# Field rows regrouped into 64 low, 128 high and 8 tail, with single mixed buffers, four output slots, finer weight loads and a new load and store schedule

A Trainium2 kernel in raw Bass, reviewed for correctness before it was run.

## The reference

~~~python
import numpy as np
import jax
import jax.numpy as jnp
def _softmax(x, axis=-1):
    return jax.nn.softmax(x, axis=axis)
def _gelu(x):
    return jax.nn.gelu(x, approximate=True)
def _silu(x):
    return jax.nn.silu(x)
def _sigmoid(x):
    return jax.nn.sigmoid(x)
def _layernorm(x, axis=-1, eps=1e-05):
    m = jnp.mean(x, axis=axis, keepdims=True)
    v = jnp.var(x, axis=axis, keepdims=True)
    return (x - m) / jnp.sqrt(v + eps)
def _scatter_add(tgt, idx, src, axis=0):
    return tgt.at[idx].add(src)
def _segment_sum(src, seg, n):
    return jax.ops.segment_sum(src, seg, n)
kernel_name = 'mk_rec_standalone_d1_rec_r8_c248be'
def setup_inputs(seed: int=0):
    np.random.seed(seed)
    _w = jnp.asarray
    def _rec_inputs():
        import jax
        import jax.numpy as jnp
        _rk = jax.random.key(seed)
        r_feature = -0.0002422 + 0.999987 * jax.random.normal(jax.random.fold_in(_rk, 1), (512, 200, 64), jnp.float32)
        return r_feature
    r_feature = _rec_inputs()
    def _L0_rec_setup():
        import jax, jax.numpy as jnp
        import numpy as np
        B, F, E = (256, 200, 64)
        key = jax.random.key(seed)
        k1, k2 = jax.random.split(key)
        feature = jax.random.normal(k1, (B, F, E), dtype=jnp.float32)
        weight = 0.01 * jax.random.normal(k2, (F, E, E), dtype=jnp.float32)
        return {'feature': feature, 'weight': weight}
    _L0_rec_all = _L0_rec_setup()
    _L0_rec_in = {k: v for k, v in _L0_rec_all.items() if k in ('weight',)}
    del _L0_rec_all
    return {'r_feature': r_feature, 'L0_rec_weight': _L0_rec_in['weight']}
def reference(r_feature, L0_rec_weight):
    import jax
    import jax.numpy as jnp
    def _L0_rec_ref(feature, weight):
        import jax, jax.numpy as jnp
        import numpy as np
        B, F, E = (256, 200, 64)
        bilinear = jnp.einsum('bie,ied->bid', feature, weight)
        out = jnp.einsum('bid,bjd->bij', bilinear, feature)
        return out
    y = _L0_rec_ref(r_feature, L0_rec_weight)
    return y
_drawn_inputs = setup_inputs
def setup_inputs(seed=0):
    import zlib
    import numpy as np
    out = dict(_drawn_inputs(seed))
    spreads = {}
    factors = {}
    for name, (base, spread) in spreads.items():
        noise = np.random.default_rng([zlib.crc32(name.encode()), seed]).standard_normal(out[name].shape)
        drawn = base * np.exp(spread * noise) if base else spread * noise
        out[name] = jnp.asarray(drawn.astype(out[name].dtype))
    for name, factor in factors.items():
        out[name] = (out[name] * factor).astype(out[name].dtype)
    return out
~~~

## The kernel before

This version passed the check below.

~~~python
import concourse.bass as bass
from concourse import mybir
F32 = mybir.dt.float32
BATCH, FIELDS, EMB = 512, 200, 64
GROUPS = 4
HALVES = 2
QUADS = BATCH // GROUPS // 4
HALF_SAMPLES = 2 * QUADS
CHUNK, CHUNKS = 64, 3
TAIL, TAIL_FIRST, TAIL_TILE = 8, 192, 32
PART = FIELDS // 2
PIECES = 8
PIECE_QUADS = QUADS // PIECES
PART0_LOADS = 8
BANK = 512
BANK_PAIRS = 4
BANK_FIELDS = BANK // HALF_SAMPLES
MIX_FIELDS = 2 * BANK_FIELDS
MIX_UNITS = CHUNK // MIX_FIELDS
TILES = QUADS // 4
MIX_AFTER = (1, 3, 5, 6)
TAIL_MIX_AFTER = 6
LAST_WAITED = MIX_AFTER[(PART - CHUNK) // MIX_FIELDS]
TAIL_AFTER = (2, 4)
SLOTS = 6
STRIPS = 2
STRIP_STORES = STRIPS * 16
W_PIECES = ((0, CHUNK), (CHUNK, 2 * CHUNK), (2 * CHUNK, FIELDS))
def half_rows(h):
    return slice(h * EMB, (h + 1) * EMB)
def next_chunk(g, c):
    return (g, c + 1) if c + 1 < CHUNKS else (g + 1, 0)
def walk(score, tail, mix, tail_mix):
    n = 0
    for m in range(MIX_UNITS):
        mix(n, 0, 0, m)
        n += 1
    for g in range(GROUPS):
        for c in range(CHUNKS):
            for t in range(TILES):
                for u in range(2):
                    score(n, g, c, t, u)
                    n += 1
                if c == 1 and t in TAIL_AFTER:
                    tail(n, g, TAIL_AFTER.index(t))
                    n += 1
                to, chunk = next_chunk(g, c)
                if t in MIX_AFTER and to < GROUPS:
                    mix(n, to, chunk, MIX_AFTER.index(t))
                    n += 1
                if c == 0 and t == TAIL_MIX_AFTER:
                    tail_mix(n, g)
                    n += 1
def count_copies():
    copies, readers, number, tiles = [], [], {}, []
    def add(n, act, dve, banks, *key):
        a, d = copies[-1] if copies else (0, 0)
        copies.append((a + act, d + dve))
        readers.append(banks)
        number[key] = n
    def score(n, g, c, t, u):
        add(n, u == 0, u == 1, ((u,), (u,)), "score", g, c, t, u)
        if u == 1:
            tiles.append(("score", g, c, t))
    def tail(n, g, e):
        add(n, e == 0, e == 1, ((e,), (e,)), "tail", g, e)
        if e == 1:
            tiles.append(("tail", g))
    def mix(n, g, c, m):
        add(n, 1 if m % 2 == 0 else 2, 2 if m % 2 == 0 else 1, ((m % 2,), (1 - m % 2,)), "mix", g, c, m)
    def tail_mix(n, g):
        add(n, 1, 1, ((0, 1), ()), "tail_mix", g)
    walk(score, tail, mix, tail_mix)
    return copies, readers, number, tiles
COPIES, READERS, NUMBER, OUT_TILES = count_copies()
TILE_OF = {tile: k for k, tile in enumerate(OUT_TILES)}
def build(nc, x, weight, out, out_tail):
    sb = lambda name, shape: nc.alloc_sbuf_tensor(name, shape, F32)
    w_sb = sb("w_sb", [128, FIELDS, EMB])
    x_sb = sb("x_sb", [128, 3, QUADS, PART, 2])
    mixed = sb("mixed", [128, 2, QUADS, CHUNK, 2])
    tails = sb("tails", [128, QUADS, 2 * TAIL_TILE // (2 * TAIL), HALVES, TAIL])
    tile = sb("tile", [128, SLOTS, 2, HALVES, 2 * FIELDS])
    psum = nc.alloc_psum_tensor("psum", [128, 2 * BANK_PAIRS, BANK], F32)
    sem = nc.alloc_semaphore
    zeroed = sem("zeroed")
    w_loaded = [sem(f"w_loaded{n}") for n in range(len(W_PIECES))]
    part0_loaded = [sem(f"part0_loaded{b}") for b in range(2)]
    part1_loaded = [sem(f"part1_loaded{p}") for p in range(PIECES)]
    unit_ready = sem("unit_ready")
    copied = [sem("copied_act"), sem("copied_dve")]
    slot_out = [sem(f"slot_out{s}") for s in range(SLOTS)]
    def load_part0(eng, g, n):
        size = QUADS // PART0_LOADS
        quads = slice(n * size, (n + 1) * size)
        eng.dma_start(x_sb[:, 2 * (g % 2), quads], x[g, 0, :, quads]).then_inc(part0_loaded[g % 2], 16)
    def load_part1(eng, g, p):
        quads = slice(p * PIECE_QUADS, (p + 1) * PIECE_QUADS)
        eng.dma_start(x_sb[:, 1, quads], x[g, 1, :, quads]).then_inc(part1_loaded[p], 16)
    with nc.Block() as block:
        @block.sync
        def _(sp):
            def load_w(n):
                a, b = W_PIECES[n]
                sp.dma_start(w_sb[:, a:b, :], weight[:, a:b, :]).then_inc(w_loaded[n], 16)
            for n in range(PART0_LOADS):
                load_part0(sp, 0, n)
            load_w(0)
            for p in range(PIECES):
                load_part1(sp, 0, p)
            load_w(1)
            load_w(2)
            for k, (kind, g, *rest) in enumerate(OUT_TILES):
                to = out_tail[g] if kind == "tail" else out[g, rest[0], rest[1]]
                for e in range(2):
                    n = NUMBER[("tail", g, e) if kind == "tail" else ("score", g, *rest, e)]
                    sp.wait_ge(copied[e], COPIES[n][e])
                for i in range(STRIPS):
                    sp.dma_start(to[i::STRIPS], tile[i::STRIPS, k % SLOTS]).then_inc(slot_out[k % SLOTS], 16)
                if kind == "score" and g + 1 < GROUPS:
                    c, t = rest
                    if c == 0:
                        load_part0(sp, g + 1, t)
                    if c == CHUNKS - 1:
                        load_part1(sp, g + 1, t)
            for s in range(SLOTS):
                sp.wait_ge(slot_out[s], STRIP_STORES * len(range(s, len(OUT_TILES), SLOTS)))
        @block.gpsimd
        def _(pool):
            nc.gpsimd.memset(tails[:], 0.0).then_inc(zeroed, 1)
        @block.tensor
        def _(pe):
            def wait_bank(n, b):
                old = n - BANK_PAIRS
                if old >= 0:
                    for e in READERS[old][b]:
                        if b == 0 or e not in READERS[old][0]:
                            pe.wait_ge(copied[e], COPIES[old][e])
            def wait_copies(n):
                for e in range(2):
                    pe.wait_ge(copied[e], COPIES[n][e])
            def wait_part0(g):
                pe.wait_ge(part0_loaded[g % 2], 16 * PART0_LOADS * (g // 2 + 1))
            def wait_part1(g, p):
                pe.wait_ge(part1_loaded[p], 16 * (g + 1))
            def x_field(g, h, field):
                part = 1 if field >= PART else 2 * (g % 2)
                return x_sb[half_rows(h), part, :, field % PART, :]
            def x_sample(g, h, quad, pair):
                return x_sb[half_rows(h), g % 2:g % 2 + 2, quad, :, pair]
            def mix(n, g, c, m):
                first = c * CHUNK + m * MIX_FIELDS
                if c == 0 and m == 0:
                    wait_part0(g)
                if g == 0 and m == 0:
                    pe.wait_ge(w_loaded[c], 16)
                if first <= PART < first + MIX_FIELDS:
                    for p in range(MIX_AFTER[m] + 1, PIECES):
                        wait_part1(g, p)
                bank = n % BANK_PAIRS * 2
                for r in range(BANK_FIELDS):
                    for swap in range(2):
                        field = first + swap * BANK_FIELDS + r
                        if r == 0:
                            wait_bank(n, swap)
                        for h in range(HALVES):
                            last = nc.tensor.matmul(
                                psum[half_rows(h ^ swap), bank + swap, r * HALF_SAMPLES:(r + 1) * HALF_SAMPLES],
                                w_sb[half_rows(h), field, :], x_field(g, h, field), start=True, stop=True)
                last.then_inc(unit_ready, 1)
            def tail_mix(n, g):
                wait_bank(n, 0)
                if g == 0:
                    pe.wait_ge(w_loaded[CHUNKS - 1], 16)
                for r in range(TAIL):
                    for h in range(HALVES):
                        last = nc.tensor.matmul(
                            psum[half_rows(h), n % BANK_PAIRS * 2, r * HALF_SAMPLES:(r + 1) * HALF_SAMPLES],
                            w_sb[half_rows(h), TAIL_FIRST + r, :], x_field(g, h, TAIL_FIRST + r),
                            start=True, stop=True)
                last.then_inc(unit_ready, 1)
            def score(n, g, c, t, u):
                if t == 0 and u == 0:
                    wait_copies(NUMBER["mix", g, c, MIX_UNITS - 1])
                if c == 0 and u == 0 and t <= LAST_WAITED:
                    wait_part1(g, t)
                for a in range(2):
                    quad = 4 * t + 2 * u + a
                    for pair in range(2):
                        for h in range(HALVES):
                            if a == 0 and pair == 0:
                                wait_bank(n, h)
                            last = nc.tensor.matmul(
                                psum[half_rows(pair), n % BANK_PAIRS * 2 + h, a * FIELDS:(a + 1) * FIELDS],
                                mixed[half_rows(h), (CHUNKS * g + c) % 2, quad, :, pair],
                                x_sample(g, h, quad, pair), start=True, stop=True)
                last.then_inc(unit_ready, 1)
            def tail(n, g, e):
                if e == 0:
                    pe.wait_ge(zeroed, 1)
                    wait_copies(NUMBER["tail_mix", g])
                for half_unit in range(2):
                    wait_bank(n, half_unit)
                    for piece in range(2):
                        for pair in range(2):
                            for column in range(4):
                                quad = 16 * e + 8 * half_unit + 4 * piece + column
                                weights = tails[:, quad].rearrange("p b h r -> p (b h r)")
                                last = nc.tensor.matmul(
                                    psum[column * TAIL_TILE:(column + 1) * TAIL_TILE,
                                         n % BANK_PAIRS * 2 + half_unit, piece * FIELDS:(piece + 1) * FIELDS],
                                    weights[:, pair * TAIL_TILE:(pair + 1) * TAIL_TILE],
                                    x_sb[:, g % 2:g % 2 + 2, quad, :, pair], start=pair == 0, stop=pair == 1)
                last.then_inc(unit_ready, 1)
            walk(score, tail, mix, tail_mix)
        def copies(eng, copy, engine):
            def copy_tile(n, k):
                if k >= SLOTS:
                    eng.wait_ge(slot_out[k % SLOTS], STRIP_STORES * (k // SLOTS))
                bank = n % BANK_PAIRS * 2
                copy(tile[:, k % SLOTS, engine], psum[:, bank:bank + 2, 0:2 * FIELDS]).then_inc(copied[engine], 1)
            def score(n, g, c, t, u):
                if u == engine:
                    eng.wait_ge(unit_ready, n + 1)
                    copy_tile(n, TILE_OF["score", g, c, t])
            def tail(n, g, e):
                if e == engine:
                    eng.wait_ge(unit_ready, n + 1)
                    copy_tile(n, TILE_OF["tail", g])
            def mix(n, g, c, m):
                eng.wait_ge(unit_ready, n + 1)
                swap = (m + engine) % 2
                source = psum[:, n % BANK_PAIRS * 2 + swap, :].rearrange(
                    "p (r q s) -> p q r s", r=BANK_FIELDS, q=QUADS)
                first = m * MIX_FIELDS + swap * BANK_FIELDS
                to = mixed[:, (CHUNKS * g + c) % 2, :, first:first + BANK_FIELDS, :]
                if swap:
                    for h in range(HALVES):
                        copy(to[half_rows(h)], source[half_rows(1 - h)]).then_inc(copied[engine], 1)
                else:
                    copy(to, source).then_inc(copied[engine], 1)
            def tail_mix(n, g):
                eng.wait_ge(unit_ready, n + 1)
                eng.wait_ge(zeroed, 1)
                source = psum[half_rows(engine), n % BANK_PAIRS * 2, :].rearrange(
                    "p (r q b) -> p q b r", r=TAIL, q=QUADS)
                copy(tails[half_rows(engine), :, 0:4:3, engine, :], source).then_inc(copied[engine], 1)
            walk(score, tail, mix, tail_mix)
        @block.scalar
        def _(act):
            copies(act, nc.scalar.copy, 0)
        @block.vector
        def _(dve):
            copies(dve, nc.vector.tensor_copy, 1)
def kernel(r_feature, L0_rec_weight):
    import numpy as np
    import concourse.bacc as bacc
    from concourse.bass_utils import run_bass_kernel_spmd
    x = np.asarray(r_feature).reshape(GROUPS, HALVES, QUADS, 2, 2, PART, EMB)
    x = np.ascontiguousarray(x.transpose(0, 4, 1, 6, 2, 5, 3)).reshape(GROUPS, 2, HALVES * EMB, QUADS, PART, 2)
    w = np.asarray(L0_rec_weight).transpose(1, 0, 2)
    w = np.ascontiguousarray(np.concatenate([w, w], axis=0))
    nc = bacc.Bacc("TRN2", target_bir_lowering=False, num_devices=1)
    args = [nc.dram_tensor("x_dram", x.shape, F32, kind="ExternalInput").ap(),
            nc.dram_tensor("w_dram", w.shape, F32, kind="ExternalInput").ap()]
    shapes = {"out_dram": (GROUPS, CHUNKS, TILES, 128, 2, HALVES, 2 * FIELDS),
              "out_tail_dram": (GROUPS, 128, 2, HALVES, 2 * FIELDS)}
    args += [nc.dram_tensor(n, s, F32, kind="ExternalOutput").ap() for n, s in shapes.items()]
    build(nc, *args)
    r = run_bass_kernel_spmd(nc, [{"x_dram": x, "w_dram": w}], core_ids=[0]).results[0]
    rows = r["out_dram"].reshape(GROUPS, CHUNKS, TILES, 2, CHUNK, 2, HALVES, 2, FIELDS)
    rows = rows.transpose(0, 6, 2, 5, 7, 3, 1, 4, 8).reshape(GROUPS, HALVES, HALF_SAMPLES, TAIL_FIRST, FIELDS)
    tail = r["out_tail_dram"].reshape(GROUPS, 4, 2, HALVES, TAIL, 2, 2, 2, FIELDS)
    tail = tail.transpose(0, 3, 5, 6, 7, 1, 2, 4, 8).reshape(GROUPS, HALVES, HALF_SAMPLES, TAIL, FIELDS)
    whole = np.concatenate([rows, tail], axis=3)
    whole[1::2] = np.concatenate([whole[1::2, ..., PART:], whole[1::2, ..., :PART]], axis=-1)
    return whole.reshape(BATCH, FIELDS, FIELDS)
~~~

## The change

The change replaces three 64-field chunks with a 64-field low block and a 128-field high block, so each high score matmul fills all 128 output partitions. While the low units of a group run, the high block is mixed. While the high units run, the next group's low block is mixed, so each block needs only one buffer. Weights now arrive in 16-field pieces so that mixing can start early. The next group's second field part is reloaded as soon as the PE has finished with its quads, without waiting for the copies to drain.

~~~diff
--- before.py
+++ after.py
@@ -5,125 +5,148 @@
 GROUPS = 4
 HALVES = 2
 QUADS = BATCH // GROUPS // 4
 HALF_SAMPLES = 2 * QUADS
-CHUNK, CHUNKS = 64, 3
+LOW, HIGH = 64, 128
 TAIL, TAIL_FIRST, TAIL_TILE = 8, 192, 32
 PART = FIELDS // 2
 PIECES = 8
 PIECE_QUADS = QUADS // PIECES
-PART0_LOADS = 8
+PART0_BLOCKS = 4
+BLOCK_QUADS = QUADS // PART0_BLOCKS
 BANK = 512
 BANK_PAIRS = 4
 BANK_FIELDS = BANK // HALF_SAMPLES
 MIX_FIELDS = 2 * BANK_FIELDS
-MIX_UNITS = CHUNK // MIX_FIELDS
-TILES = QUADS // 4
-MIX_AFTER = (1, 3, 5, 6)
-TAIL_MIX_AFTER = 6
-LAST_WAITED = MIX_AFTER[(PART - CHUNK) // MIX_FIELDS]
-TAIL_AFTER = (2, 4)
-SLOTS = 6
+LOW_MIXES, HIGH_MIXES = LOW // MIX_FIELDS, HIGH // MIX_FIELDS
+LOW_TILES, HIGH_TILES = QUADS // 4, QUADS // 2
+HIGH_MIX_AFTER = ((1, 1), (3, 1), (4, 1), (5, 0), (5, 1), (6, 0), (6, 1), (7, 0))
+TAIL_MIX_AFTER = (7, 1)
+LOW_MIX_AFTER = ((3, 1), (6, 1), (9, 1), (12, 1))
+CROSSING = (PART - LOW) // MIX_FIELDS
+LAST_WAITED = HIGH_MIX_AFTER[CROSSING][0]
+SLOTS = 4
 STRIPS = 2
 STRIP_STORES = STRIPS * 16
-W_PIECES = ((0, CHUNK), (CHUNK, 2 * CHUNK), (2 * CHUNK, FIELDS))
+W_PIECES = FIELDS // MIX_FIELDS + 1
+TAIL_PIECE = W_PIECES - 1
 def half_rows(h):
     return slice(h * EMB, (h + 1) * EMB)
-def next_chunk(g, c):
-    return (g, c + 1) if c + 1 < CHUNKS else (g + 1, 0)
-def walk(score, tail, mix, tail_mix):
+def walk(low, high, tail, low_mix, high_mix, tail_mix):
     n = 0
-    for m in range(MIX_UNITS):
-        mix(n, 0, 0, m)
+    for m in range(LOW_MIXES):
+        low_mix(n, 0, m)
         n += 1
     for g in range(GROUPS):
-        for c in range(CHUNKS):
-            for t in range(TILES):
-                for u in range(2):
-                    score(n, g, c, t, u)
+        for t in range(LOW_TILES):
+            for u in range(2):
+                low(n, g, t, u)
+                n += 1
+                if (t, u) in HIGH_MIX_AFTER:
+                    high_mix(n, g, HIGH_MIX_AFTER.index((t, u)))
                     n += 1
-                if c == 1 and t in TAIL_AFTER:
-                    tail(n, g, TAIL_AFTER.index(t))
+                if (t, u) == TAIL_MIX_AFTER:
+                    tail_mix(n, g)
                     n += 1
-                to, chunk = next_chunk(g, c)
-                if t in MIX_AFTER and to < GROUPS:
-                    mix(n, to, chunk, MIX_AFTER.index(t))
-                    n += 1
-                if c == 0 and t == TAIL_MIX_AFTER:
-                    tail_mix(n, g)
+        for e in range(2):
+            tail(n, g, e)
+            n += 1
+        for t in range(HIGH_TILES):
+            for u in range(2):
+                high(n, g, t, u)
+                n += 1
+                if (t, u) in LOW_MIX_AFTER and g + 1 < GROUPS:
+                    low_mix(n, g + 1, LOW_MIX_AFTER.index((t, u)))
                     n += 1
 def count_copies():
     copies, readers, number, tiles = [], [], {}, []
     def add(n, act, dve, banks, *key):
         a, d = copies[-1] if copies else (0, 0)
         copies.append((a + act, d + dve))
         readers.append(banks)
         number[key] = n
-    def score(n, g, c, t, u):
-        add(n, u == 0, u == 1, ((u,), (u,)), "score", g, c, t, u)
+    def low(n, g, t, u):
+        add(n, u == 0, u == 1, ((u,), (u,)), "low", g, t, u)
         if u == 1:
-            tiles.append(("score", g, c, t))
+            tiles.append(("low", g, t))
+    def high(n, g, t, u):
+        add(n, u == 0, u == 1, ((u,), (u,)), "high", g, t, u)
+        if u == 1:
+            tiles.append(("high", g, t))
     def tail(n, g, e):
-        add(n, e == 0, e == 1, ((e,), (e,)), "tail", g, e)
+        add(n, e == 0, e == 1, ((e,), (e,)), "tail", g, 0, e)
         if e == 1:
-            tiles.append(("tail", g))
-    def mix(n, g, c, m):
-        add(n, 1 if m % 2 == 0 else 2, 2 if m % 2 == 0 else 1, ((m % 2,), (1 - m % 2,)), "mix", g, c, m)
+            tiles.append(("tail", g, 0))
+    def mix(n, m, *key):
+        add(n, 1 if m % 2 == 0 else 2, 2 if m % 2 == 0 else 1, ((m % 2,), (1 - m % 2,)), *key)
+    def low_mix(n, g, m):
+        mix(n, m, "low_mix", g, m)
+    def high_mix(n, g, m):
+        mix(n, m, "high_mix", g, m)
     def tail_mix(n, g):
         add(n, 1, 1, ((0, 1), ()), "tail_mix", g)
-    walk(score, tail, mix, tail_mix)
+    walk(low, high, tail, low_mix, high_mix, tail_mix)
     return copies, readers, number, tiles
 COPIES, READERS, NUMBER, OUT_TILES = count_copies()
 TILE_OF = {tile: k for k, tile in enumerate(OUT_TILES)}
-def build(nc, x, weight, out, out_tail):
+def build(nc, x, weight, out_low, out_high, out_tail):
     sb = lambda name, shape: nc.alloc_sbuf_tensor(name, shape, F32)
     w_sb = sb("w_sb", [128, FIELDS, EMB])
     x_sb = sb("x_sb", [128, 3, QUADS, PART, 2])
-    mixed = sb("mixed", [128, 2, QUADS, CHUNK, 2])
+    mixed_low = sb("mixed_low", [128, QUADS, LOW, 2])
+    mixed_high = sb("mixed_high", [128, QUADS, HIGH, 2])
     tails = sb("tails", [128, QUADS, 2 * TAIL_TILE // (2 * TAIL), HALVES, TAIL])
     tile = sb("tile", [128, SLOTS, 2, HALVES, 2 * FIELDS])
     psum = nc.alloc_psum_tensor("psum", [128, 2 * BANK_PAIRS, BANK], F32)
     sem = nc.alloc_semaphore
     zeroed = sem("zeroed")
-    w_loaded = [sem(f"w_loaded{n}") for n in range(len(W_PIECES))]
+    w_loaded = [sem(f"w_loaded{n}") for n in range(W_PIECES)]
     part0_loaded = [sem(f"part0_loaded{b}") for b in range(2)]
     part1_loaded = [sem(f"part1_loaded{p}") for p in range(PIECES)]
     unit_ready = sem("unit_ready")
     copied = [sem("copied_act"), sem("copied_dve")]
     slot_out = [sem(f"slot_out{s}") for s in range(SLOTS)]
-    def load_part0(eng, g, n):
-        size = QUADS // PART0_LOADS
-        quads = slice(n * size, (n + 1) * size)
-        eng.dma_start(x_sb[:, 2 * (g % 2), quads], x[g, 0, :, quads]).then_inc(part0_loaded[g % 2], 16)
+    def load_part0(eng, g, b, i):
+        quads = slice(b * BLOCK_QUADS, (b + 1) * BLOCK_QUADS)
+        eng.dma_start(x_sb[i::STRIPS, 2 * (g % 2), quads], x[g, 0, i::STRIPS, quads]).then_inc(
+            part0_loaded[g % 2], 16)
     def load_part1(eng, g, p):
         quads = slice(p * PIECE_QUADS, (p + 1) * PIECE_QUADS)
         eng.dma_start(x_sb[:, 1, quads], x[g, 1, :, quads]).then_inc(part1_loaded[p], 16)
     with nc.Block() as block:
         @block.sync
         def _(sp):
             def load_w(n):
-                a, b = W_PIECES[n]
-                sp.dma_start(w_sb[:, a:b, :], weight[:, a:b, :]).then_inc(w_loaded[n], 16)
-            for n in range(PART0_LOADS):
-                load_part0(sp, 0, n)
-            load_w(0)
+                fields = slice(n * MIX_FIELDS, min((n + 1) * MIX_FIELDS, FIELDS))
+                sp.dma_start(w_sb[:, fields, :], weight[:, fields, :]).then_inc(w_loaded[n], 16)
+            def store(k, to):
+                for i in range(STRIPS):
+                    sp.dma_start(to[i::STRIPS], tile[i::STRIPS, k % SLOTS]).then_inc(slot_out[k % SLOTS], 16)
+            for b in range(PART0_BLOCKS):
+                for i in range(STRIPS):
+                    load_part0(sp, 0, b, i)
+            for n in range(LOW_MIXES):
+                load_w(n)
             for p in range(PIECES):
                 load_part1(sp, 0, p)
-            load_w(1)
-            load_w(2)
-            for k, (kind, g, *rest) in enumerate(OUT_TILES):
-                to = out_tail[g] if kind == "tail" else out[g, rest[0], rest[1]]
+                if p in (1, 3):
+                    load_w(LOW_MIXES + p // 2)
+            for n in range(LOW_MIXES + 2, W_PIECES):
+                load_w(n)
+            for k, (kind, g, t) in enumerate(OUT_TILES):
+                if kind == "high" and t % 2 == 1 and g + 1 < GROUPS:
+                    sp.wait_ge(unit_ready, NUMBER["high", g, t, 1] + 1)
+                    load_part1(sp, g + 1, t // 2)
                 for e in range(2):
-                    n = NUMBER[("tail", g, e) if kind == "tail" else ("score", g, *rest, e)]
-                    sp.wait_ge(copied[e], COPIES[n][e])
-                for i in range(STRIPS):
-                    sp.dma_start(to[i::STRIPS], tile[i::STRIPS, k % SLOTS]).then_inc(slot_out[k % SLOTS], 16)
-                if kind == "score" and g + 1 < GROUPS:
-                    c, t = rest
-                    if c == 0:
-                        load_part0(sp, g + 1, t)
-                    if c == CHUNKS - 1:
-                        load_part1(sp, g + 1, t)
+                    sp.wait_ge(copied[e], COPIES[NUMBER[kind, g, t, e]][e])
+                if kind == "low":
+                    store(k, out_low[g, t])
+                    if g + 1 < GROUPS:
+                        load_part0(sp, g + 1, t // STRIPS, t % STRIPS)
+                elif kind == "high":
+                    store(k, out_high[g, t])
+                else:
+                    store(k, out_tail[g])
             for s in range(SLOTS):
                 sp.wait_ge(slot_out[s], STRIP_STORES * len(range(s, len(OUT_TILES), SLOTS)))
         @block.gpsimd
         def _(pool):
@@ -138,26 +161,18 @@
                             pe.wait_ge(copied[e], COPIES[old][e])
             def wait_copies(n):
                 for e in range(2):
                     pe.wait_ge(copied[e], COPIES[n][e])
-            def wait_part0(g):
-                pe.wait_ge(part0_loaded[g % 2], 16 * PART0_LOADS * (g // 2 + 1))
             def wait_part1(g, p):
                 pe.wait_ge(part1_loaded[p], 16 * (g + 1))
             def x_field(g, h, field):
                 part = 1 if field >= PART else 2 * (g % 2)
                 return x_sb[half_rows(h), part, :, field % PART, :]
             def x_sample(g, h, quad, pair):
                 return x_sb[half_rows(h), g % 2:g % 2 + 2, quad, :, pair]
-            def mix(n, g, c, m):
-                first = c * CHUNK + m * MIX_FIELDS
-                if c == 0 and m == 0:
-                    wait_part0(g)
-                if g == 0 and m == 0:
-                    pe.wait_ge(w_loaded[c], 16)
-                if first <= PART < first + MIX_FIELDS:
-                    for p in range(MIX_AFTER[m] + 1, PIECES):
-                        wait_part1(g, p)
+            def mix(n, g, first):
+                if g == 0:
+                    pe.wait_ge(w_loaded[first // MIX_FIELDS], 16)
                 bank = n % BANK_PAIRS * 2
                 for r in range(BANK_FIELDS):
                     for swap in range(2):
                         field = first + swap * BANK_FIELDS + r
@@ -167,23 +182,32 @@
                             last = nc.tensor.matmul(
                                 psum[half_rows(h ^ swap), bank + swap, r * HALF_SAMPLES:(r + 1) * HALF_SAMPLES],
                                 w_sb[half_rows(h), field, :], x_field(g, h, field), start=True, stop=True)
                 last.then_inc(unit_ready, 1)
+            def low_mix(n, g, m):
+                if m == 0:
+                    pe.wait_ge(part0_loaded[g % 2], 16 * STRIPS * PART0_BLOCKS * (g // 2 + 1))
+                mix(n, g, m * MIX_FIELDS)
+            def high_mix(n, g, m):
+                if m == CROSSING:
+                    for p in range(LAST_WAITED + 1, PIECES):
+                        wait_part1(g, p)
+                mix(n, g, LOW + m * MIX_FIELDS)
             def tail_mix(n, g):
                 wait_bank(n, 0)
                 if g == 0:
-                    pe.wait_ge(w_loaded[CHUNKS - 1], 16)
+                    pe.wait_ge(w_loaded[TAIL_PIECE], 16)
                 for r in range(TAIL):
                     for h in range(HALVES):
                         last = nc.tensor.matmul(
                             psum[half_rows(h), n % BANK_PAIRS * 2, r * HALF_SAMPLES:(r + 1) * HALF_SAMPLES],
                             w_sb[half_rows(h), TAIL_FIRST + r, :], x_field(g, h, TAIL_FIRST + r),
                             start=True, stop=True)
                 last.then_inc(unit_ready, 1)
-            def score(n, g, c, t, u):
+            def low(n, g, t, u):
                 if t == 0 and u == 0:
-                    wait_copies(NUMBER["mix", g, c, MIX_UNITS - 1])
-                if c == 0 and u == 0 and t <= LAST_WAITED:
+                    wait_copies(NUMBER["low_mix", g, LOW_MIXES - 1])
+                if u == 0 and t <= LAST_WAITED:
                     wait_part1(g, t)
                 for a in range(2):
                     quad = 4 * t + 2 * u + a
                     for pair in range(2):
@@ -191,10 +215,23 @@
                             if a == 0 and pair == 0:
                                 wait_bank(n, h)
                             last = nc.tensor.matmul(
                                 psum[half_rows(pair), n % BANK_PAIRS * 2 + h, a * FIELDS:(a + 1) * FIELDS],
-                                mixed[half_rows(h), (CHUNKS * g + c) % 2, quad, :, pair],
+                                mixed_low[half_rows(h), quad, :, pair],
                                 x_sample(g, h, quad, pair), start=True, stop=True)
+                last.then_inc(unit_ready, 1)
+            def high(n, g, t, u):
+                if t == 0 and u == 0:
+                    wait_copies(NUMBER["high_mix", g, HIGH_MIXES - 1])
+                quad = 2 * t + u
+                for pair in range(2):
+                    for h in range(HALVES):
+                        if pair == 0:
+                            wait_bank(n, h)
+                        last = nc.tensor.matmul(
+                            psum[:, n % BANK_PAIRS * 2 + h, pair * FIELDS:(pair + 1) * FIELDS],
+                            mixed_high[half_rows(h), quad, :, pair],
+                            x_sample(g, h, quad, pair), start=True, stop=True)
                 last.then_inc(unit_ready, 1)
             def tail(n, g, e):
                 if e == 0:
                     pe.wait_ge(zeroed, 1)
@@ -211,42 +248,48 @@
                                          n % BANK_PAIRS * 2 + half_unit, piece * FIELDS:(piece + 1) * FIELDS],
                                     weights[:, pair * TAIL_TILE:(pair + 1) * TAIL_TILE],
                                     x_sb[:, g % 2:g % 2 + 2, quad, :, pair], start=pair == 0, stop=pair == 1)
                 last.then_inc(unit_ready, 1)
-            walk(score, tail, mix, tail_mix)
+            walk(low, high, tail, low_mix, high_mix, tail_mix)
         def copies(eng, copy, engine):
             def copy_tile(n, k):
+                eng.wait_ge(unit_ready, n + 1)
                 if k >= SLOTS:
                     eng.wait_ge(slot_out[k % SLOTS], STRIP_STORES * (k // SLOTS))
                 bank = n % BANK_PAIRS * 2
                 copy(tile[:, k % SLOTS, engine], psum[:, bank:bank + 2, 0:2 * FIELDS]).then_inc(copied[engine], 1)
-            def score(n, g, c, t, u):
+            def low(n, g, t, u):
                 if u == engine:
-                    eng.wait_ge(unit_ready, n + 1)
-                    copy_tile(n, TILE_OF["score", g, c, t])
+                    copy_tile(n, TILE_OF["low", g, t])
+            def high(n, g, t, u):
+                if u == engine:
+                    copy_tile(n, TILE_OF["high", g, t])
             def tail(n, g, e):
                 if e == engine:
-                    eng.wait_ge(unit_ready, n + 1)
-                    copy_tile(n, TILE_OF["tail", g])
-            def mix(n, g, c, m):
+                    copy_tile(n, TILE_OF["tail", g, 0])
+            def mix(n, m, mixed):
                 eng.wait_ge(unit_ready, n + 1)
                 swap = (m + engine) % 2
                 source = psum[:, n % BANK_PAIRS * 2 + swap, :].rearrange(
                     "p (r q s) -> p q r s", r=BANK_FIELDS, q=QUADS)
                 first = m * MIX_FIELDS + swap * BANK_FIELDS
-                to = mixed[:, (CHUNKS * g + c) % 2, :, first:first + BANK_FIELDS, :]
+                to = mixed[:, :, first:first + BANK_FIELDS, :]
                 if swap:
                     for h in range(HALVES):
                         copy(to[half_rows(h)], source[half_rows(1 - h)]).then_inc(copied[engine], 1)
                 else:
                     copy(to, source).then_inc(copied[engine], 1)
+            def low_mix(n, g, m):
+                mix(n, m, mixed_low)
+            def high_mix(n, g, m):
+                mix(n, m, mixed_high)
             def tail_mix(n, g):
                 eng.wait_ge(unit_ready, n + 1)
                 eng.wait_ge(zeroed, 1)
                 source = psum[half_rows(engine), n % BANK_PAIRS * 2, :].rearrange(
                     "p (r q b) -> p q b r", r=TAIL, q=QUADS)
                 copy(tails[half_rows(engine), :, 0:4:3, engine, :], source).then_inc(copied[engine], 1)
-            walk(score, tail, mix, tail_mix)
+            walk(low, high, tail, low_mix, high_mix, tail_mix)
         @block.scalar
         def _(act):
             copies(act, nc.scalar.copy, 0)
         @block.vector
@@ -262,16 +305,19 @@
     w = np.ascontiguousarray(np.concatenate([w, w], axis=0))
     nc = bacc.Bacc("TRN2", target_bir_lowering=False, num_devices=1)
     args = [nc.dram_tensor("x_dram", x.shape, F32, kind="ExternalInput").ap(),
             nc.dram_tensor("w_dram", w.shape, F32, kind="ExternalInput").ap()]
-    shapes = {"out_dram": (GROUPS, CHUNKS, TILES, 128, 2, HALVES, 2 * FIELDS),
+    shapes = {"out_low_dram": (GROUPS, LOW_TILES, 128, 2, HALVES, 2 * FIELDS),
+              "out_high_dram": (GROUPS, HIGH_TILES, 128, 2, HALVES, 2 * FIELDS),
               "out_tail_dram": (GROUPS, 128, 2, HALVES, 2 * FIELDS)}
     args += [nc.dram_tensor(n, s, F32, kind="ExternalOutput").ap() for n, s in shapes.items()]
     build(nc, *args)
     r = run_bass_kernel_spmd(nc, [{"x_dram": x, "w_dram": w}], core_ids=[0]).results[0]
-    rows = r["out_dram"].reshape(GROUPS, CHUNKS, TILES, 2, CHUNK, 2, HALVES, 2, FIELDS)
-    rows = rows.transpose(0, 6, 2, 5, 7, 3, 1, 4, 8).reshape(GROUPS, HALVES, HALF_SAMPLES, TAIL_FIRST, FIELDS)
+    low = r["out_low_dram"].reshape(GROUPS, LOW_TILES, 2, LOW, 2, HALVES, 2, FIELDS)
+    low = low.transpose(0, 5, 1, 4, 6, 2, 3, 7).reshape(GROUPS, HALVES, HALF_SAMPLES, LOW, FIELDS)
+    high = r["out_high_dram"].reshape(GROUPS, HIGH_TILES, HIGH, 2, HALVES, 2, FIELDS)
+    high = high.transpose(0, 4, 1, 3, 5, 2, 6).reshape(GROUPS, HALVES, HALF_SAMPLES, HIGH, FIELDS)
     tail = r["out_tail_dram"].reshape(GROUPS, 4, 2, HALVES, TAIL, 2, 2, 2, FIELDS)
     tail = tail.transpose(0, 3, 5, 6, 7, 1, 2, 4, 8).reshape(GROUPS, HALVES, HALF_SAMPLES, TAIL, FIELDS)
-    whole = np.concatenate([rows, tail], axis=3)
+    whole = np.concatenate([low, high, tail], axis=3)
     whole[1::2] = np.concatenate([whole[1::2, ..., PART:], whole[1::2, ..., :PART]], axis=-1)
     return whole.reshape(BATCH, FIELDS, FIELDS)
~~~

## The check

The check is the build for the chip, then a run in the instruction-level simulator with its race detector on. The run must end, and the outputs must be finite and agree with the reference within bounds. The ways it can end:

A. it passes
B. a data race: two accesses to the same memory (SBUF, PSUM or DRAM) that nothing orders, a PSUM bank conflict among them
C. a semaphore race: a wait that different increments can meet, or an increment or clear that is not ordered with a wait and can change what the wait sees
D. deadlock or hang: instructions wait on each other for ever, whether the build finds the cycle, the simulator stops, or the run times out
E. NaN or inf turns up in an output or on the way
F. wrong values: finite, but they differ from the reference by more than the check allows
G. a read of memory that was never written or still holds another tile's data, or an access out of bounds
H. the build refuses the kernel: no space, an operand or instruction that the hardware rules do not allow, or a check of the builder such as low-precision accumulation
I. the chip stops the program with an error

## The review, before the run

**Space.** Bytes per partition are `w_sb` 51200, `x_sb` 76800, `mixed_low` 16384, `mixed_high` 32768, `tails` 8192 and `tile` 25600. The sum is 210944. The Trainium skill's SBUF page leaves about 208 KiB (212992) after the descriptor scratch, so it fits with about 1,900 to spare. PSUM still takes all eight banks.

**PSUM banks.** One group is 63 units: 16 low, 8 high mixes, 1 tail mix, 2 tails, 32 high and 4 low mixes. Group 3 lacks the low mixes. `wait_bank` looks back four units.
- The doubtful case is `tail_mix` at offset 24, because offset 20 is high mix 6, whose two banks have different readers.
- `tail_mix` writes only bank 0 and waits for ACT, which reads bank 0 of an even mix.
- Bank 1 is next written at offset 28. `READERS` for the tail mix is `((0, 1), ())`, so that unit first waits for both engines past offset 24. DVE's offset-20 copies are then done.
- In `high`, row tile h always writes `bank + h`, so the two row tiles never share a bank. All 128 partitions and columns 0:400 are written before the copy.

**mixed_low and mixed_high, now single.**
- `low_mix(g+1)` copies wait for a `unit_ready` value later than every `low(g)`. `high_mix(g+1)` copies likewise follow every `high(g)`.
- Reads are guarded by `wait_copies` on the last mix, whose cumulative counts cover both engines.
- Four mixes of 16 fill 64 fields and eight fill 128, so nothing is read unwritten.

**x_sb part 0.** Loads for g+1 go to the parity last read by g-1, and SP has already seen `low(g, t)` copied. There are eight loads of 16, and the wait is `16 * STRIPS * PART0_BLOCKS * (g // 2 + 1)`, or 128 per use. The two strips write disjoint partitions.

**x_sb part 1.**
- SP waits for `NUMBER["high", g, t, 1] + 1` at odd t. Quad 2t+1 is then the last of piece t // 2.
- All mix, low and tail readers of that group come earlier in PE order. The low mixes running among the high units touch only fields 0 to 63, which lie in part 0.
- On the read side, `low` waits for pieces 0 to 4. High mix 2 (fields 96 to 111) follows `(4, 1)` and waits for pieces 5 to 7.

**Weights.** Thirteen pieces are each loaded once: 0–3, then 4 and 5 after p=1 and p=3, then 6–12. The waits use `first // MIX_FIELDS` (0–11) and `TAIL_PIECE` (12).

**Output slots.** There are 25 tiles per group and 100 in all, so 25 per slot. Each tile adds 32. Reuse waits for `32 * (k // 4)` and the final wait is 800. Both copy engines wait.

**Semaphores.** `copied[e]` and `unit_ready` each have one producer in program order. A load semaphore receives its next generation only after PE has passed the previous wait.

**Deadlock.** SP's new `unit_ready` wait at tile k comes after tiles up to k-1 have been copied and their stores issued. PE therefore needs only older copies and slots already on their way out. `tail` directly after `tail_mix` stalls PE, but those copies depend only on slots whose stores SP can issue.

**Host layout.** Low partitions are (pair, field) and the free axes are (u, half, a, j). The transpose yields t, u, a, pair, which matches quad 4t+2u+a. High yields t, u, pair, matching 2t+u. Concatenation on axis 3 gives 64+128+8. The odd-group column swap is unchanged. Arithmetic stays fp32.

**Least trusted.** The `x_sb[i::STRIPS, ...]` loads put two unordered DMAs on interleaved partitions of one SBUF region. Exact addresses do not overlap, and the stores already read SBUF and write DRAM with this stride. Only a coarse overlap test would object. The thin SBUF margin is second.

A 87%, B 4%, C 1%, D 2%, E 0.5%, F 1.5%, G 1%, H 2.5%, I 0.5%.

Forecast: A.

## The result

The version passed the check. It also gave the right result on a Trainium2 chip.

## Why

The version passed the simulator check and gave the right result on a Trainium2 chip. No run leaves a guard out, so what follows is a reading of the code, and every slip named is not run.

**Part 1 of `x_sb`, now refilled ahead of the copies.**
- There is one part 1 buffer for all groups. SP refills it while the PE is still in the high units, as it did in the last chunk before, but now without waiting for the copies.
- The guard is `sp.wait_ge(unit_ready, NUMBER["high", g, t, 1] + 1)` at odd t, before `load_part1(sp, g + 1, t // 2)`.
- Piece t // 2 holds quads 2t-2 to 2t+1, and unit (t, 1) reads quad 2t+1, the last of them.
- The low, high-mix, tail-mix and tail units of group g all come before the high units in `walk`. The low mixes among the high units read fields 0 to 63, which lie in part 0.
- Waiting on unit (t, 0) instead would have let the load overwrite quad 2t+1 before its last read.

**Waiting for the refill.**
- `low` waits for piece t up to `LAST_WAITED`, which is 4.
- The first mix to reach field 100 is high mix 2 (`CROSSING` is 2). It sits after (4, 1) and waits for pieces 5 to 7.
- Moving that mix to an earlier tile while keeping a fixed 4 would have left a piece unwaited.

**The single mixed buffers.**
- Copies into `mixed_low` for g+1 wait for a `unit_ready` value beyond every `low(g)`. Copies into `mixed_high` for g wait for one beyond every `high(g-1)`.
- The first low and first high unit of a group each call `wait_copies` on the last mix of their block.
- A low mix for g+1 placed before the last low unit of g would have needed the second buffer back, or copies that wait for a later `unit_ready` value.

**PSUM across the tail mix.**
- At offset 20 of a group, high mix 6 has ACT reading bank 0 and DVE reading bank 1 of its pair. The tail mix at offset 24 reuses the pair, but writes bank 0 only.
- Before bank 1 is written at offset 28, the first tail unit at offset 25 runs `wait_copies(NUMBER["tail_mix", g])`. That covers both engines past offset 24, so it also covers the DVE copies from offset 20.
- In `high`, the two row halves write `n % BANK_PAIRS * 2 + h`, so they never share a bank.

**Progress.**
- In SP's code, the wait for unit (t, 1) of tile k stands after the stores of all tiles up to k-1.
- The bank wait of that unit looks four units back, to a low mix's copies or to a copy into tile k-1 at the latest. A copy into tile k-1 needs the store of tile k-5, which SP has already issued.
- Had the wait covered a later unit, whose bank wait needed a copy that waits for the store of tile k itself, a cycle would have been possible.

**Counts.** Part 0 gets eight loads of 16 per use, against a wait of 128. A group has 25 tiles, so 100 tiles give each of four slots 25 uses of 32, which matches the final wait of 800.

**Space.** The buffers take 210944 bytes per partition. `mixed` grew by 16384 in total, and cutting `SLOTS` from 6 to 4 gave back 12800. Six slots would have needed 223744, above the 212992 the review cites.

**Not settled.** The result does not show how much slack each guard has, or whether some guards are redundant. It says nothing about speed either.

## On a chip

A simulator pass does not by itself show that matmuls from the two row halves stay clear of each other in PSUM on silicon. The Trainium skill's PSUM page says that row tiles writing one bank and quadrant together can raise an error or silently give wrong sums. The code gives each half its own bank in `high`, and the reported chip run came out right.

## The review in hindsight

The forecast was right. The step that decided it was checking the part 1 refill: the review tied `NUMBER["high", g, t, 1] + 1` to quad 2t+1 as the last of piece t // 2, and then showed that the interleaved low mixes read only part 0. The deadlock paragraph also rests on the right fact, that stores up to k-1 are issued before SP's new wait.

One attribution is incomplete. For bank 1 after the tail mix, the review says the unit at offset 28 "first waits for both engines past offset 24" because of `READERS`. That is true, but the tail unit at offset 25 already waits for both engines through `wait_copies(NUMBER["tail_mix", g])`. The bank was safe before the line the review credits.

The place it trusted least, the loads through `x_sb[i::STRIPS, ...]`, gave no trouble in the check or on the chip. The review had correctly noted that their addresses do not overlap.

## What to carry to other kernels

When a double buffer becomes single, list the readers of the old contents in program order and find the semaphore value that comes after the last of them. When a refill moves ahead of the copy-out, match the last quad of each piece to the unit whose completion is waited on. Then check that this unit needs no store standing behind the wait in the same queue. When a schedule table changes, recompute every constant derived from it, such as which mix first reaches newly loaded data.
